# A change to a kernel

A Trainium2 kernel in raw Bass. Each change is traced through the code before it is run; then its result is given, and at the end why.

## The inputs

The reference program's inputs, by name, type and shape:

~~~text
x: float32 [2, 1024, 256]
ctx_1024: float32 [2, 77, 256]
mask_BxS2_if1: int32 [2, 77]
L0_attn_qW: float32 [4, 64, 64]
L0_attn_qb: float32 [4, 64]
L0_attn_kW: float32 [4, 64, 64]
L0_attn_kb: float32 [4, 64]
L0_attn_vW: float32 [4, 64, 64]
L0_attn_vb: float32 [4, 64]
L0_attn_oW: float32 [4, 64, 64]
L0_attn_ob: float32 [4, 64]
L0_attn_J: float32 [256]
L0_xattn_W0: float32 [256, 256]
L0_xattn_W1: float32 [256, 256]
L0_ffn_w1: float32 [8, 256, 1024]
L0_ffn_b1: float32 [8, 1024]
L0_ffn_w2: float32 [8, 1024, 256]
L0_ffn_b2: float32 [8, 256]
L1_attn_A_param: float32 [256]
L1_attn_B_vec: float32 [256]
L1_attn_C_vec: float32 [256]
L1_attn_D_vec: float32 [256]
L1_attn_W_proj: float32 [256, 256]
L1_attn_b_proj: float32 [256]
L1_attn_gamma: float32 [256]
L1_attn_beta: float32 [256]
L1_xattn_Wq: float32 [256, 256]
L1_xattn_bq: float32 [256]
L1_xattn_Wk: float32 [256, 256]
L1_xattn_bk: float32 [256]
L1_xattn_Wv: float32 [256, 256]
L1_xattn_bv: float32 [256]
L1_xattn_Wo: float32 [256, 256]
L1_xattn_bo: float32 [256]
L1_ffn_w_gate: float32 [768, 256]
L1_ffn_w_up: float32 [768, 256]
L1_ffn_w_down: float32 [256, 768]
~~~

## The kernel

This version passes the check below. Parts that the changes do not touch are left out, as marked.

~~~python
from contextlib import ExitStack
import concourse.bass as bass
import numpy as np
from concourse import mybir
F32 = mybir.dt.float32
F16 = mybir.dt.float16
BF16 = mybir.dt.bfloat16
I16 = mybir.dt.int16
U16 = mybir.dt.uint16
I32 = mybir.dt.int32
ACT = mybir.ActivationFunctionType
ALU = mybir.AluOpType
AX = mybir.AxisListType
MAXABS = bass.bass_isa.ReduceOp.absmax
P = 128
B, L, D = 2, 1024, 256
T = B * L // P
TB = T // B
KD = D // P
H, DH = 16, 16
NP = H // 2
UN = B * NP
NQ = 4
DQ = D // NQ
LC = 77
E, FF = 8, 1024
FT = FF // P
TE = T // E
# ... lines 29 to 43 left out
LN_A, LN_B, LN_C, LN_E, LN_F = 0, 8, 8 + G4, 8 + 3 * G4 + E, 9 + 4 * G4 + E
# ... lines 45 to 52 left out
HT = 13
# ... lines 54 to 79 left out
def decoder(nc, a, out):
    w_kept = nc.dram_tensor("w_kept", (P, 18, D), F32, kind="Internal").ap()
    with ExitStack() as ctx:
        sems = {}
        def sem(name):
            if name not in sems:
                sems[name] = ctx.enter_context(nc.semaphore(name))
            return sems[name]
        WORDS = 53200
        arena = ctx.enter_context(nc.sbuf_tensor("arena", [P, WORDS], F32))
        PS = ctx.enter_context(nc.psum_tensor("banks", [P, 8, 512], F32))
# ... lines 91 to 108 left out
        ident = keep(P)
# ... lines 110 to 126 left out
        vraw = keep(P)
        vecT = keep(E * FT + 6 * KD)
        b1T = vecT[:, 0:E * FT].rearrange("p (e k) -> p e k", e=E)
        convA, convB, convC, convD, bqT, bkT = (vecT[:, E * FT + KD * i:E * FT + KD * i + KD] for i in range(6))
# ... lines 131 to 146 left out
        Wmem = l0x(2, KD, D)
        WoRaw = Wmem[:, 0]
        vtmp = Wmem[:, 1]
        ctxv = l0x(B, D)
        ctxT = l0x(KD, B * LC)
        CWT = l0x(KD, 2, B * LC)
        Gm = l0x(B, LC)
        keepm = l0x(B * LC)
        maskb = l0x(B, LC, dt=BF16)
# ... lines 156 to 163 left out
        for _ in range(4):
            W1r.append(ring(KD, FF))
            W2r.append(ring(FT, D))
# ... lines 167 to 190 left out
        rden = [a5(NP, 4) for _ in range(2)]
# ... lines 192 to 196 left out
        hT = [mid(FT, TE * P) for _ in range(2)]
        b2b = mid(E, D)
# ... lines 199 to 204 left out
        ctxR = zz(B, KD, HEAD2 + LC + HEAD2)
        zz(B * KD * HC * LC - B * KD * (P + HEAD2))
# ... lines 207 to 209 left out
        Kbd = zz(KD, B, HC, LC)
        Vx = zz(B, KD, 2, P)
        zz(B * KD * 3 * P)
# ... lines 213 to 216 left out
        kTx = zz(B * LC)
        cb = at(28672, 28672 + 4 * LC * G4 + B * KD * HC * LC)
# ... lines 219 to 258 left out
        def bank(n, dt=F32):
            v = PS[:, n, :]
            return v if dt == F32 else v.bitcast(dt)
# ... lines 262 to 264 left out
        def _(sp):
# ... lines 266 to 269 left out
            for g in range(G4):
                sp.dma_start(X[:, 4 * g:4 * g + 4, :], xf[:, 4 * g:4 * g + 4, :]).then_inc(sem(f"x_in{g}"), 16)
                if g == 0:
                    for m, b in enumerate(("qb", "kb", "vb", "ob")):
                        sp.dma_start(braw[:, m].rearrange("p w o -> p (w o)"),
                                     row(a["L0_attn_" + b].rearrange("w o -> (w o)")).to_broadcast([P, D])).then_inc(sem("quat_b_in"), 16)
            sp.wait_ge(sem("ctx_zeroed"), 1)
            for b in range(B):
                sp.dma_start(ctxv[0:LC, b, :], a["ctx_1024"][b]).then_inc(sem("mem_in"), 16)
            sp.dma_start(vraw[0:E * FT], a["L0_ffn_b1"].rearrange("e (k p) -> (e k) p", p=P)).then_inc(sem("vec_in"), 16)
            for i, w in enumerate(("attn_A_param", "attn_B_vec", "attn_C_vec", "attn_D_vec", "xattn_bq", "xattn_bk")):
                sp.dma_start(vraw[E * FT + KD * i:E * FT + KD * i + KD], a["L1_" + w].rearrange("(k p) -> k p", p=P)).then_inc(sem("vec_in"), 16)
            for i in range(2):
                sp.dma_start(Wmem[:, i], a[f"L0_xattn_W{i}"].rearrange("(k p) d -> p k d", p=P)).then_inc(sem("mem_in"), 16)
            sp.dma_start(keepm.bitcast(I32), a["mask_BxS2_if1"].rearrange("b l -> (b l)").rearrange("(a n) -> a n", a=1)
                         .to_broadcast([P, B * LC])).then_inc(sem("mem_in"), 16)
# ... lines 286 to 319 left out
            for i, w in enumerate(("L1_attn_b_proj", "L1_attn_gamma", "L1_attn_beta", "L1_xattn_bo")):
                sp.dma_start(bc1[:, i], row(a[w]).to_broadcast([P, D])).then_inc(sem("l1_w_in"), 16)
            sp.dma_start(bvb, row(a["L1_xattn_bv"]).to_broadcast([P, D])).then_inc(sem("l1_w_in"), 16)
            sp.dma_start(b2b.rearrange("p e d -> p (e d)"), row(a["L0_ffn_b2"].rearrange("e d -> (e d)")).to_broadcast([P, E * D])).then_inc(sem("ffn_b_in"), 16)
            sp.wait_ge(sem("mem_cw"), KD)
# ... lines 325 to 342 left out
        def _(pool):
            pool.memset(ident, 0.0).then_inc(sem("const"), 1)
            pool.memset(ctxv.rearrange("p b d -> p (b d)"), 0.0).then_inc(sem("ctx_zeroed"), 1)
            pool.wait_ge(sem("const"), 1)
            pool.affine_select(out=ident, in_=ident, compare_op=ALU.not_equal, fill=1.0, base=0,
                               pattern=[[-1, P]], channel_multiplier=1).then_inc(sem("const"), 1)
            pool.wait_ge(sem("const"), 2)
            pool.tensor_copy(ident16, ident).then_inc(sem("const"), 1)
# ... lines 351 to 355 left out
            pool.memset(Gm.rearrange("p b l -> p (b l)"), 0.0).then_inc(sem("const"), 1)
            for w in range(2):
                pool.memset(VS[w].rearrange("p t h w -> p (t h w)"), 0.0).then_inc(sem("const"), 1)
            def ln_power(step, n, at=0):
                pool.wait_ge(sem("ln_stat"), step + 1)
                pool.tensor_scalar(veps[:, at:at + n], mv[:, at:at + n, 1], LN_EPS, None, ALU.add).then_inc(sem("ln_eps"), 1)
                pool.wait_ge(sem("ln_eps"), step + 1)
                pool.tensor_tensor(rstd[:, at:at + n], veps[:, at:at + n], expo[:, at:at + n], ALU.pow).then_inc(sem("ln_rstd"), 1)
            def low_part(t):
                pool.wait_ge(sem("qn"), t + 1)
                pool.wait_ge(sem("qk_hi"), t + 1)
                u0 = NP * (t // TB)
                src = qn[t % 2].rearrange("p m c d -> p m (c d)").rearrange("p m (u w) -> p m u w", u=NP)
                for m in range(2):
                    hi, lo = (QKH[:, m, u0:u0 + NP, t % TB, part, :] for part in range(2))
# ... lines 371 to 398 left out
            def late_low(t):
                pool.wait_ge(sem("qn"), t + 1)
                u0 = NP * (t // TB)
                src = qn[t % 2].rearrange("p m c d -> p m (c d)").rearrange("p m (u w) -> p m u w", u=NP)
                for m in range(2):
                    hi, lo = (QKH[:, m, u0:u0 + NP, t % TB, part, :] for part in range(2))
                    ins = pool.tensor_tensor(lo, src[:, m], hi, ALU.subtract)
                ins.then_inc(sem("qk_lo"), 1)
            def x_plus_bias(g):
                pool.wait_ge(sem("x_tr"), 4 * g + 4)
                pool.tensor_tensor(X[:, 4 * g:4 * g + 4, :], X[:, 4 * g:4 * g + 4, :],
                                   bq4[:, 3:4, :].to_broadcast([P, 4, D]), ALU.add).then_inc(sem("x_plus_bo"), 1)
# ... lines 411 to 434 left out
            def rows_kept(part, s, base, step, sign):
                for q in range(2):
                    v = vmask[:, part, 4 * q + s:4 * q + s + 1]
                    ins = pool.affine_select(out=v, in_=v, compare_op=ALU.is_ge, fill=0.0, base=base + step * q, pattern=[[1, 1]],
# ... lines 439 to 451 left out
            def x_plus_b2(e):
                pool.wait_ge(sem("xg_tr"), FFN_X + e // 2 + 1)
                pool.tensor_tensor(X[:, 2 * e:2 * e + 2, :], X[:, 2 * e:2 * e + 2, :],
                                   b2b[:, e:e + 1, :].to_broadcast([P, 2, D]), ALU.add).then_inc(sem("x_plus_b2"), 1)
# ... lines 456 to 459 left out
            def x_plus_bproj(g):
                pool.wait_ge(sem("ln_c"), 2 * g + 2)
                pool.tensor_tensor(XB3[g], X[:, 4 * g:4 * g + 4, :], bc1[:, 0:1, :].to_broadcast([P, 4, D]), ALU.add).then_inc(sem("x3_plus"), 1)
            def x_plus_beta(g):
                pool.tensor_tensor(XG[g], X[:, 4 * g:4 * g + 4, :], bc1[:, 2:3, :].to_broadcast([P, 4, D]), ALU.add).then_inc(sem("x3_plus"), 1)
            def x_plus_bo(g):
                pool.wait_ge(sem("xg_tr"), XA_N[g] + 1)
                pool.tensor_tensor(X[:, 4 * g:4 * g + 4, :], X[:, 4 * g:4 * g + 4, :],
                                   bc1[:, 3:4, :].to_broadcast([P, 4, D]), ALU.add).then_inc(sem("x_plus_box"), 1)
            def weights(n):
                pool.wait_ge(sem("xa_rs"), n + 1)
                pool.tensor_tensor(Ex[n % 4], Ex[n % 4], rdx[:, n % 4, :, None].to_broadcast([P, HC, LC]), ALU.mult).then_inc(sem("xa_w"), 1)
            for e in range(E - 2):
# ... lines 473 to 475 left out
                if e == 1:
                    for n in range(4, E):
# ... lines 478 to 489 left out
            ln_power(LN_CN[E - 2], 2, 4)
            pool.wait_ge(sem("ln_c"), E - 1)
# ... lines 492 to 495 left out
            for n in range(UX):
                if n + 2 < UX:
                    weights(n + 2)
                if n == 0:
                    ln_power(LN_CN[E - 1], 2, 4)
# ... lines 501 to 504 left out
                for step in XA_LN.get(n, ()):
                    ln_power(step, 4)
# ... lines 507 to 520 left out
        def _(act):
            act.dma_start(Jb, row(a["L0_attn_J"]).to_broadcast([P, D])).then_inc(sem("j_in"), 16)
# ... lines 523 to 536 left out
            def v_evac(t):
                act.wait_ge(sem("v_mm"), t + 1)
                act.activation(VV[:, NP * (t // TB):NP * (t // TB) + NP, t % TB, :],
                               bank(3 + 2 * (t % 2))[:, 0:D].rearrange("p (u w) -> p u w", u=NP), ACT.Copy).then_inc(sem("v_evac"), 1)
# ... lines 541 to 551 left out
            def high(t):
                act.wait_ge(sem("qn"), t + 1)
                u0 = NP * (t // TB)
                act.activation(QKH[:, :, u0:u0 + NP, t % TB, 0, :],
                               qn[t % 2].rearrange("p m c d -> p m (c d)").rearrange("p m (u w) -> p m u w", u=NP), ACT.Copy).then_inc(sem("qk_hi"), 1)
            act.wait_ge(sem("const"), 9)
            x_evac(0)
            for t in range(HT):
# ... lines 560 to 567 left out
                v_evac(t)
# ... lines 569 to 586 left out
            act.wait_ge(sem("mem_ctxT"), 1)
            act.wait_ge(sem("pv_done"), TB * UN)
            for b in range(B):
                rows = ctxT[:, :, LC * b:LC * b + LC]
# ... lines 591 to 604 left out
            def mem_exp(hop, s):
                t0, t1 = MEM_SETS[s]
                act.wait_ge(sem("mem_d"), MEM_AT[hop, s] + 1)
                for t in range(t0, t1):
                    at = 2 * LC * (t - t0) + LC * hop
# ... lines 610 to 643 left out
            act.wait_ge(sem("vec_T"), 1)
            act.activation(sc[:, 20:22], convA, ACT.Sigmoid).then_inc(sem("conv_a"), 1)
            xT_evac(FFN_X, 0)
            act.sem_inc(sem("ffn_h_free"), FT)
            def expert_gelu(e, slot, y_count):
                for f in range(FT):
# ... lines 650 to 793 left out
        def _(dve):
# ... lines 795 to 819 left out
            def mask():
                dve.wait_ge(sem("mem_in"), 16 * 5)
                link(dve.tensor_scalar(maskb.rearrange("p b l -> p (b l)"), keepm.bitcast(I32), 0.0, MASKED, ALU.is_equal, ALU.mult))
                dve.tensor_scalar(keepm, maskb.rearrange("p b l -> p (b l)"), 0.0, -1.0, ALU.is_equal, ALU.mult).then_inc(sem("mem_mask"), 1)
# ... lines 824 to 830 left out
            def normed(t):
# ... lines 832 to 836 left out
                dve.tensor_tensor(qn[t % 2], qk_sb[t], nrm[t % 2][:, :, None, :].to_broadcast([P, 2, NQ, DQ]), ALU.mult).then_inc(sem("qn"), 1)
            def low_part(t):
                dve.wait_ge(sem("qn"), t + 1)
                u0 = NP * (t // TB)
                src = qn[t % 2].rearrange("p m c d -> p m (c d)").rearrange("p m (u w) -> p m u w", u=NP)
                hi, lo = (QKH[:, :, u0:u0 + NP, t % TB, part, :] for part in range(2))
                link(dve.tensor_copy(hi, src))
                dve.tensor_tensor(lo, src, hi, ALU.subtract).then_inc(sem("qk_lo"), 1)
            def stage_queries(u):
                w = u % 2
                if u == NP:
# ... lines 848 to 862 left out
            def stage_values(u):
                w = u % 2
                if u == NP:
                    dve.wait_ge(sem("v_evac"), T)
                if u == 0:
                    dve.wait_ge(sem("j_exp"), 1)
                    dve.wait_ge(sem("const"), 9)
                    dve.wait_ge(sem("v_evac"), TB)
                    dve.tensor_scalar(bq4[:, 2], bq4[:, 2], ec, None, ALU.mult)
                    for v in range(2):
                        ins = dve.tensor_scalar(VS[v][:, :, :, DH:DH + 1], ones[:, 0:1, None, None].to_broadcast([P, TB, 2, 1]), ec, None, ALU.mult)
# ... lines 874 to 876 left out
                for h in range(2):
                    bias = bq4[:, 2, 2 * DH * (u % NP) + DH * h:2 * DH * (u % NP) + DH * h + DH]
                    ins = dve.scalar_tensor_tensor(VS[w][:, :, h, 0:DH], VV[:, u, :, DH * h:DH * h + DH], ec,
                                                   bias[:, None, :].to_broadcast([P, TB, DH]), ALU.mult, ALU.add)
                ins.then_inc(sem("vs"), 1)
            def quantised(n, part):
                s6 = slice(6 * n, 6 * n + 6)
                w = wq[:, s6].rearrange("p k (j i) -> p (k j) i", i=BLK)
                wi = wint[:, s6].rearrange("p k (j i) -> p (k j) i", i=BLK)
                s, r = (v[:, s6].rearrange("p k j -> p (k j)") for v in (wsc, wrc))
                if part == 0:
                    dve.wait_ge(sem(("w_gate_raw", "w_up_raw", "w_down_raw")[n]), 16)
                    link(dve.tensor_reduce(s, w, AX.X, ALU.max, apply_absolute_value=True))
                    link(dve.tensor_scalar(s, s, float(np.float32(1) / np.float32(7)), 1e-12, ALU.mult, ALU.max))
                elif part == 1:
                    link(dve.reciprocal(r, s))
                    link(dve.tensor_tensor(wi, w, r[:, :, None].to_broadcast([P, 48, BLK]), ALU.mult))
                else:
                    dve.tensor_tensor(w, wi, s[:, :, None].to_broadcast([P, 48, BLK]), ALU.mult).then_inc(sem("w_deq"), 1)
            def late_x(t):
                dve.wait_ge(sem("x_tr"), t + 1)
                dve.tensor_copy(xTs[t % 2], bank(7)[:, 0:D].rearrange("p (k n) -> p k n", k=KD)).then_inc(sem("xT"), 1)
            def late_biased(t):
                dve.wait_ge(sem("qk_mm"), t + 1)
                dve.tensor_tensor(qk_sb[t].rearrange("p m c d -> p (m c d)"), bank(7), bq4[:, 0:2].rearrange("p m d -> p (m d)"),
                                  ALU.add).then_inc(sem("qk_biased"), 1)
            def late_qn(t):
                y, v = nrm[t % 2].rearrange("p m d -> p (m d)"), n2[t % 2].rearrange("p m d -> p (m d)")
                w = sq[t % 2][:, 0:2 * DQ]
                dve.wait_ge(sem("n2"), t + 1)
                dve.wait_ge(sem("qk_lo"), t - 1)
                link(dve.tensor_scalar(v, v, 1.0 / QK_UP ** 2, QUAT_EPS / QK_UP ** 2, ALU.mult, ALU.add))
                link(dve.tensor_scalar(y.bitcast(I32), v.bitcast(I32), -0.5, float(RSQRT_SEED), ALU.mult, ALU.add))
                for _ in range(3):
                    link(dve.scalar_tensor_tensor(w, y, -0.5, y, ALU.mult, ALU.mult))
                    link(dve.tensor_tensor(w, w, v, ALU.mult))
                    link(dve.scalar_tensor_tensor(y, w, 1.5, y, ALU.add, ALU.mult))
                link(dve.tensor_tensor(qn[t % 2], qk_sb[t], nrm[t % 2][:, :, None, :].to_broadcast([P, 2, NQ, DQ]), ALU.mult))
                u0 = NP * (t // TB)
                dve.tensor_copy(QKH[:, :, u0:u0 + NP, t % TB, 0, :],
                                qn[t % 2].rearrange("p m c d -> p m (c d)").rearrange("p m (u w) -> p m u w", u=NP)).then_inc(sem("qn"), 1)
            def late_v(t):
                dve.wait_ge(sem("v_mm"), t + 1)
                dve.tensor_copy(VV[:, NP * (t // TB):NP * (t // TB) + NP, t % TB, :],
                                bank(7)[:, 0:D].rearrange("p (u w) -> p u w", u=NP)).then_inc(sem("v_evac"), 1)
            def stats(tiles, at=0):
                view, n = tiles
                for j in range(n):
                    ins = dve.bn_stats(bstat[:, at + j, :], view(j))
                link(ins)
                for j in range(n):
                    ins = dve.bn_aggr(mv[:, at + j, :], bstat[:, at + j, :])
                return ins
            def normalise(src, dst, n, at=0):
                for j in range(n):
                    ins = dve.tensor_scalar(dst(j), src(j), mv[:, at + j, 0:1], rstd[:, at + j:at + j + 1], ALU.subtract, ALU.mult)
                return ins
            def pair(q):
                t = TB * (q // 4) + q % 4
                return lambda j: X[:, t + 4 * j, :]
            def first_heads(q, part):
                dve.wait_ge(sem("o_tr"), 2 * q + part + 1)
                if part == 0 and q >= 2:
                    dve.wait_ge(sem("at_tr"), q - 1)
                o = bank(7).rearrange("p (u j w) -> p u j w", u=4, j=4)
                link(dve.reciprocal(rden0, o[:, :, :, DH]))
                for half in range(2):
                    ins = dve.tensor_tensor(ATT0[q % 2][:, half, P * part:P * part + P].rearrange("p (u h d) -> p u h d", u=4, h=2),
                                            o[:, :, half::2, 0:DH], rden0[:, :, half::2, None].to_broadcast([P, 4, 2, DH]), ALU.mult)
                link(ins)
                dve.sem_inc(sem("att"), 1)
            def first_turned(q):
                dve.wait_ge(sem("at_tr"), q + 1)
                dve.tensor_copy(OT0.rearrange("p h k n -> p (h k n)"), bank(7)).then_inc(sem("oT"), 1)
            def out_residual(r, b):
                t = TB * (r // 4) + r % 4
                dve.wait_ge(sem("wo_mm"), r + 1)
                dve.wait_ge(sem("x_plus_bo"), G4 if r >= 4 else 2)
                xv = X[:, t:t + 5:4, :]
                link(dve.tensor_tensor(xv, bank(b).rearrange("p (h d) -> p h d", h=2), xv, ALU.add))
                stats((pair(r), 2), 2 * (r % 2)).then_inc(sem("ln_stat"), 1)
# ... lines 958 to 963 stand in the diff
                    stage_keys(u + 1)
                    stage_values(u + 1)
                if 1 <= u <= 9:
                    quantised((u - 1) // 3, (u - 1) % 3)
                late = HT + u // 2
                if late < T and u % 2 == 0:
                    late_x(late)
                if late < T and u % 2 == 1:
                    late_biased(late)
                if u < HT - TB:
                    late_qn(TB + u)
                if u in (HT - TB, HT - TB + 1):
# ... lines 976 to 981 stand in the diff
                        if q >= 1:
                            out_norm(q - 1)
                        first_heads(q, 0)
                        first_heads(q, 1)
                    else:
                        first_turned(q)
                        out_residual(q, 7)
                dve.wait_ge(sem("pv_done"), TB * u + TB)
                dve.tensor_copy(OSB[:, u], bank(6)).then_inc(sem("o_evac"), 1)
                if u == HT - TB:
# ... lines 992 to 1012 stand in the diff
                    normed(TB - 1)
                if t == TB + 1:
                    low_part(TB - 1)
                    stage_queries(0)
                if t == TB + 2:
                    stage_keys(0)
                if t == TB + 3:
                    stage_values(0)
            for u in range(UN):
                attn_unit(u)
            for q in range(4, 8 + 3):
                if q < 8:
                    dve.wait_ge(sem("o_tr"), q + 5)
                    if q >= 6:
                        dve.wait_ge(sem("at_tr"), q - 1)
                    o = PS[:, 2 * (q % 2):2 * (q % 2) + 2, :].rearrange("p a b -> p (a b)").rearrange("p (u j w) -> p u j w", u=NP, j=4)
                    link(dve.reciprocal(rden[q % 2], o[:, :, :, DH]))
                    for half in range(2):
                        ins = dve.tensor_tensor(ATT[q % 2][:, half].rearrange("p (u h d) -> p u h d", u=NP, h=2),
                                                o[:, :, half::2, 0:DH], rden[q % 2][:, :, half::2, None].to_broadcast([P, NP, 2, DH]), ALU.mult)
                    ins.then_inc(sem("att"), 1)
                if q == 5:
                    out_norm(3)
                if 6 <= q < 8 + 2:
                    out_residual(q - 2, 6 + q % 2)
                if q >= 7:
                    out_norm(q - 3)
            def mem_lowest(hop, s):
                t0, t1 = MEM_SETS[s]
                dve.wait_ge(sem("mem_h" if hop else "mem_s"), s + 1)
                dve.tensor_reduce(memS[:, 0, t0:t1],
                                  bank(2 + s)[:, 0:2 * LC * (t1 - t0)].rearrange("p (j i l) -> p j i l", i=2, l=LC)[:, :, hop, :],
                                  AX.X, ALU.min).then_inc(sem("mem_d"), 1)
            def mem_weights(hop, s):
                t0, t1 = MEM_SETS[s]
                dve.wait_ge(sem("mem_e"), MEM_AT[hop, s] + 1)
                link(dve.reciprocal(memS[:, 2, t0:t1], memS[:, 1, t0:t1]))
                dve.tensor_tensor(memE[:, t0:t1, :], memE[:, t0:t1, :], memS[:, 2, t0:t1, None].to_broadcast([P, t1 - t0, LC]),
                                  ALU.mult).then_inc(sem("mem_w"), 1)
            def mem_summed(s):
                t0, t1 = MEM_SETS[s]
                dve.wait_ge(sem("mem_wtr"), MEM_AT[1, s] + 1)
                w = memT[0:LC, P * t0:P * t1]
                dve.tensor_tensor(w, bank(1)[0:LC, 0:P * (t1 - t0)], w, ALU.add).then_inc(sem("mem_wsum"), 1)
            def mem_residual(g):
                dve.wait_ge(sem("mem_o"), g + 1)
                xv = X[:, 4 * g:4 * g + 4, :]
                b0 = MEM_OUT[g][0]
                dve.scalar_tensor_tensor(xv.rearrange("p t d -> p (t d)"), xv.rearrange("p t d -> p (t d)"), 2.0,
                                         PS[:, b0:b0 + 2, :].rearrange("p a b -> p (a b)"), ALU.mult, ALU.add).then_inc(sem("mem_y"), 1)
            def mem_stats(g):
                dve.wait_ge(sem("mem_y"), g + 1)
                stats((lambda j: X[:, 4 * g + j, :], 4), 4 * (g % 2)).then_inc(sem("ln_stat"), 1)
            def mem_norm(g):
                dve.wait_ge(sem("ln_rstd"), LN_B + g + 1)
                view = lambda j: X[:, 4 * g + j, :]
                normalise(view, view, 4, 4 * (g % 2)).then_inc(sem("ln_b"), 1)
            mem_lowest(0, 0)
            mem_lowest(0, 1)
            mem_weights(0, 0)
            mem_lowest(0, 2)
            mem_weights(0, 1)
            mem_lowest(0, 3)
            mem_weights(0, 2)
            mem_lowest(1, 0)
            mem_weights(0, 3)
            mem_lowest(0, 4)
            mem_weights(1, 0)
            mem_lowest(1, 1)
            mem_weights(0, 4)
            mem_lowest(0, 5)
            mem_weights(1, 1)
            mem_summed(0)
            mem_weights(0, 5)
            mem_lowest(1, 2)
            mem_summed(1)
            mem_lowest(1, 3)
            mem_weights(1, 2)
            mem_weights(1, 3)
# ... lines 1092 to 1113 left out
            for c in range(KD):
                dve.wait_ge(sem("l1_k_mm"), 1)
                link(dve.tensor_scalar(kTx, bank(6)[:, D * c:D * c + B * LC], bkT[:, c:c + 1], -DH ** -0.5, ALU.add, ALU.mult))
                for h in range(HC):
                    ins = dve.tensor_scalar(Kbd[:, c, :, h, :], kTx.rearrange("p (b l) -> p b l", b=B), hmask[:, h:h + 1], None, ALU.mult)
                link(ins)
            dve.sem_inc(sem("l1_kv"), 1)
            def value_rows(i):
                dve.wait_ge(sem("l1_v_mm"), i + 1)
                v = vtmp.rearrange("p k d -> p (k d)").rearrange("p (b k h d) -> p b k h d", b=B, k=KD, h=HC)
                link(dve.tensor_tensor(vtmp, bank(V_BANK[i]).rearrange("p (b d) -> p b d", b=B), bvb[:, None, :].to_broadcast([P, B, D]), ALU.add))
                for b in range(B):
                    for k in range(KD):
                        ins = dve.tensor_tensor(Vx[:, b, k, i].rearrange("p (h d) -> p h d", h=HC), v[:, b, k],
                                                vmask[:, i, :, None].to_broadcast([P, HC, DH]), ALU.mult)
                link(ins)
                dve.sem_inc(sem("l1_kv"), 1)
            def powers():
                dve.wait_ge(sem("conv_a"), 1)
                for k in range(KD):
                    dve.memset(Apow[:, k, 0:1], 1.0)
                    ins = dve.tensor_tensor_scan(Apow[:, k, 1:L], sc[:, 20 + k:21 + k].to_broadcast([P, L - 1]),
                                                 ones.to_broadcast([P, L - 1]), 1.0, ALU.mult, ALU.mult)
# ... lines 1137 to 1141 left out
            def convolved(g, k, part):
# ... lines 1143 to 1145 left out
                if part == 0:
# ... lines 1147 to 1150 left out
                    link(dve.tensor_tensor_scan(r, ones.to_broadcast([P, 4 * P]), conv_z, carry[:, k:k + 1] if g % 2 else 0.0, ALU.mult, ALU.add))
# ... lines 1152 to 1198 left out
            def x_norm(step, g):
                dve.wait_ge(sem("ln_rstd"), step + 1)
# ... lines 1201 to 1207 left out
            for e in range(1, E - 2):
# ... lines 1209 to 1224 left out
            expert_stats(E - 2, 4)
            expert_norm(E - 2, 4)
# ... lines 1227 to 1273 left out
            expert_stats(E - 1, 4)
            lowest(4)
            expert_norm(E - 1, 4)
# ... lines 1277 to 1390 left out
                stats((lambda j: X[:, t + j, :], n), FINAL_AT[i]).then_inc(sem("ln_stat"), 1)
            def final_norm(i):
                t, n = FINAL[i]
                view = lambda j: X[:, t + j, :]
                dve.wait_ge(sem("ln_rstd"), LN_F + i + 1)
                normalise(view, view, n, FINAL_AT[i]).then_inc(sem("ln_f"), 1)
            for i in range(len(FINAL)):
                t = FINAL[i][0]
                final_sum(i)
                for q in range(t + 8, min(t + 12, T)) if t % 4 == 0 else ():
                    f_round(q)
                if t < T - 2:
                    final_norm(i)
            final_norm(len(FINAL) - 2)
            final_norm(len(FINAL) - 1)
        @block.tensor
        def _(pe):
            pe.wait_ge(sem("const"), 9)
            def x_turn(t):
                pe.wait_ge(sem(f"x_in{t // 4}"), 16)
                if t >= 2:
                    pe.wait_ge(sem("xT"), t - 1)
                for k in range(KD):
                    mm = pe.transpose(bank(t % 2)[:, P * k:P * k + P], X[:, t, P * k:P * k + P], ident)
                mm.then_inc(sem("x_tr"), 1)
            def project(t):
                pe.wait_ge(sem("xT"), t + 1)
                if t >= 2:
                    pe.wait_ge(sem("qk_biased"), t - 1)
                    pe.wait_ge(sem("v_evac"), t - 1)
                pb = 2 + 2 * (t % 2)
                for k in range(KD):
                    mm = pe.matmul(bank(pb), xTs[t % 2][:, k], Wq4[:, k, 0:2, :].rearrange("p m d -> p (m d)"), start=(k == 0), stop=(k == KD - 1))
                mm.then_inc(sem("qk_mm"), 1)
                for k in range(KD):
                    mm = pe.matmul(bank(pb + 1)[:, 0:D], xTs[t % 2][:, k], Wq4[:, k, 2, :], start=(k == 0), stop=(k == KD - 1))
                mm.then_inc(sem("v_mm"), 1)
            def scores(n):
                u, kt, half = n // (2 * TB), n // 2 % TB, n % 2
                if n % (2 * TB) == 0:
                    pe.wait_ge(sem("q_turned"), 16 * u + 16)
                    pe.wait_ge(sem("k_turned"), 16 * u + 16)
                if n >= 3:
                    pe.wait_ge(sem("exp_done"), n - 2)
                for h in range(2):
                    mm = pe.matmul(bank(2 * (n % 3) + h), KT[u % 2][64 * h:64 * h + 64, P * kt:P * kt + P],
                                   QT[u % 2][64 * h:64 * h + 64, 512 * half:512 * half + 512], start=True, stop=True)
                mm.then_inc(sem("qk_done"), 1)
            def values(u, kt):
                w = u % 2
                pe.wait_ge(sem("exp_done"), 2 * (TB * u + kt) + 2)
                if kt == 0:
                    pe.wait_ge(sem("vs"), u + 1)
                    if u >= 1:
                        pe.wait_ge(sem("o_evac"), u)
                for h in range(2):
                    for half in range(2):
                        j = 2 * h + half
                        mm = pe.matmul(PS[32 * j:32 * j + 32, 6, :], VS[w][:, kt, h, :], PT[kt % 2][:, half, h, :],
                                       start=(kt == 0), stop=(kt == TB - 1))
                mm.then_inc(sem("pv_done"), 1)
            def late_turn(t):
                pe.wait_ge(sem("v_evac"), t)
                for k in range(KD):
                    mm = pe.transpose(bank(7)[:, P * k:P * k + P], X[:, t, P * k:P * k + P], ident)
                mm.then_inc(sem("x_tr"), 1)
            def late_project(t, k, m):
                x = xTs[t % 2]
                if m == 0 and k == 0:
                    pe.wait_ge(sem("xT"), t + 1)
                if m == 2 and k == 0:
                    pe.wait_ge(sem("qk_biased"), t + 1)
                c = D * (m % 2)
                mm = pe.matmul(bank(7)[:, c:c + D], x[:, k], Wq4[:, k, m, :], start=(k == 0), stop=(k == KD - 1))
                if k == KD - 1 and m >= 1:
                    mm.then_inc(sem(("qk_mm", "v_mm")[m - 1]), 1)
            def first_turn(q, part):
                if part:
                    pe.wait_ge(sem("att"), 2 * q + 1)
# ... lines 1470 to 1476 stand in the diff
                mm.then_inc(sem("o_tr"), 1)
            def first_att_turn(q):
                pe.wait_ge(sem("att"), 2 * q + 2)
                for n in range(4):
                    mm = pe.transpose(bank(7)[:, P * n:P * n + P], ATT0[q % 2][:, n // 2, P * (n % 2):P * (n % 2) + P], ident)
                mm.then_inc(sem("at_tr"), 1)
            def first_proj(q, half, k):
                if half == 0 and k == 0:
                    pe.wait_ge(sem("oT"), q + 1)
                mm = pe.matmul(bank(7)[:, D * half:D * half + D], OT0[:, half, k], Wq4[:, k, 3, :], start=(k == 0), stop=(k == KD - 1))
                if half == 1 and k == KD - 1:
                    mm.then_inc(sem("wo_mm"), 1)
            def first_out(q, step):
                if step in (0, 5):
                    first_turn(q, step // 5)
                if step == 9:
# ... lines 1493 to 1498 stand in the diff
                        if n < 2 * TB * UN:
                            scores(n)
                    late, step = HT + u // 2, TB * (u % 2) + kt
                    if late < T and step == 0:
                        late_turn(late)
# ... lines 1504 to 1509 stand in the diff
            pe.wait_ge(sem("quat_w"), 1)
            pe.wait_ge(sem("quat_w_upper"), 1)
            for t in range(HT):
# ... lines 1513 to 1543 stand in the diff
                scores(n)
            for u in range(UN):
                attn_unit(u)
            def out_turn(q):
                b, i = q // 4, q % 4
                if q == 4:
                    pe.wait_ge(sem("o_evac"), UN)
                if q >= 6:
                    pe.wait_ge(sem("att"), q + 3)
                for n in range(NP):
                    mm = pe.transpose(PS[:, 2 * (q % 2) + n // 4, P * (n % 4):P * (n % 4) + P], OSB[:, NP * b + n, P * i:P * i + P], ident)
                mm.then_inc(sem("o_tr"), 1)
            def att_turn(q):
                pe.wait_ge(sem("att"), q + 5)
                if q >= 6:
                    pe.wait_ge(sem("oT"), q - 1)
                for n in range(4):
                    mm = pe.transpose(bank(4 + q % 2)[:, P * n:P * n + P], ATT[q % 2][:, n // 2, P * (n % 2):P * (n % 2) + P], ident)
                mm.then_inc(sem("at_tr"), 1)
            def out_proj(q):
                pe.wait_ge(sem("oT"), q + 1)
                if q == 5:
                    pe.wait_ge(sem("ln_stat"), LN_A + 4)
                if q >= 6:
                    pe.wait_ge(sem("ln_stat"), LN_A + q - 1)
                for half in range(2):
                    for k in range(KD):
                        mm = pe.matmul(bank(6 + q % 2)[:, D * half:D * half + D], OT[q % 2][:, half, k], Wq4[:, k, 3, :], start=(k == 0), stop=(k == KD - 1))
                mm.then_inc(sem("wo_mm"), 1)
            out_turn(4)
            for q in range(4, 8 + 1):
                if q + 1 < 8:
                    out_turn(q + 1)
                if q < 8:
                    att_turn(q)
                if q >= 5:
                    out_proj(q - 1)
            def x_group_turn(ready, n, turn, g, b0=0, lag=0):
                pe.wait_ge(sem(ready), n)
                if turn > lag:
                    pe.wait_ge(sem("xgT"), turn - lag)
                for k in range(KD):
                    for j in range(4):
                        mm = pe.transpose(bank(b0 + k)[:, P * j:P * j + P], X[:, 4 * g + j, P * k:P * k + P], ident)
                mm.then_inc(sem("xg_tr"), 1)
            def l1_turn(n):
                pe.wait_ge(sem("l1_w_in"), 16 * 9)
                if n == 4:
                    pe.wait_ge(sem("l1_wo_in"), 16)
                if n == 2:
                    pe.wait_ge(sem("mem_wT"), NS)
                if n >= 3:
                    pe.wait_ge(sem("l1_wT"), n)
                src = l1raw[n] if n < 4 else WoRaw
                for k in range(KD):
                    for m in range(KD):
                        mm = pe.transpose(bank(L1_BANK[n])[:, D * k + P * m:D * k + P * m + P], src[:, m, P * k:P * k + P], ident)
                mm.then_inc(sem("l1_wtr"), 1)
            def mem_scores(s):
                t0, t1 = MEM_SETS[s]
                b, cols = t0 // TB, 2 * LC * (t1 - t0)
                pe.wait_ge(sem("xgT"), MEM_X + (t1 - 1) // 4 + 1)
                if s in (2, 3):
                    pe.wait_ge(sem("l1_wT"), s - 1)
                if s >= 4:
                    pe.wait_ge(sem("ln_stat"), LN_A + s + 3)
                if s == 0:
                    pe.wait_ge(sem("magic"), 2)
                pe.matmul(bank(2 + s)[:, 0:cols].rearrange("p (n l) -> p n l", l=LC), ones_b[0:1, :],
                          maskb[0:1, b:b + 1, :].to_broadcast([1, 2 * (t1 - t0), LC]), start=True, stop=False)
                for t in range(t0, t1):
                    o = bank(2 + s)[:, 2 * LC * (t - t0):2 * LC * (t - t0) + 2 * LC].rearrange("p (i l) -> p i l", i=2)
                    for k in range(KD):
                        mm = pe.matmul(o, XT[:, k, P * t:P * t + P], CWT[:, k, :, LC * b:LC * b + LC], start=False,
                                       stop=(t == t1 - 1 and k == KD - 1))
                mm.then_inc(sem("mem_s"), 1)
            def mem_hop(s):
                t0, t1 = MEM_SETS[s]
                pe.wait_ge(sem("mem_g"), 1)
                pe.wait_ge(sem("mem_wT"), s + 1)
                for t in range(t0, t1):
                    at = 2 * LC * (t - t0) + LC
                    mm = pe.matmul(bank(2 + s)[:, at:at + LC], memT[0:LC, P * t:P * t + P], Gm[0:LC, t0 // TB, :], start=False, stop=True, skip_group_check=True)
                mm.then_inc(sem("mem_h"), 1)
            def mem_turn(hop, s):
                t0, t1 = MEM_SETS[s]
                pe.wait_ge(sem("mem_w"), MEM_AT[hop, s] + 1)
                if s == 0:
                    pe.wait_ge(sem("xgT"), MEM_X + G4)
                else:
                    pe.wait_ge(sem("mem_wsum" if hop else "mem_wT"), s)
                for t in range(t0, t1):
                    mm = pe.transpose(bank(hop)[0:LC, P * (t - t0):P * (t - t0) + P], memE[:, t, :], ident)
                mm.then_inc(sem("mem_wtr"), 1)
            def mem_output(g):
# ... lines 1639 to 1644 left out
                for j in range(4):
                    mm = pe.matmul(PS[:, b0 + j // 2, D * (j % 2):D * (j % 2) + D], memT[0:LC, P * (4 * g + j):P * (4 * g + j) + P],
                                   ctxv[0:LC, g // 2, :], start=True, stop=True)
# ... lines 1648 to 1684 left out
            def context_keys():
                pe.wait_ge(sem("mem_y"), G4 - 1)
                for c in range(KD):
                    for k in range(KD):
                        mm = pe.matmul(bank(6)[:, D * c:D * c + B * LC], WkT[:, k, P * c:P * c + P], ctxT[:, k, :], start=(k == 0), stop=(k == KD - 1))
                mm.then_inc(sem("l1_k_mm"), 1)
            def context_values(i):
                pe.wait_ge(sem("ctx_rep"), B)
                if i == 1:
                    pe.wait_ge(sem("l1_kv"), 1)
                for b in range(B):
# ... lines 1696 to 1706 left out
            def hidden(e):
# ... lines 1708 to 1710 left out
                for f in range(FT):
# ... lines 1712 to 1717 left out
            def output(e, tiles=range(TE)):
# ... lines 1719 to 1723 left out
                if e == E - 1:
# ... lines 1725 to 1727 left out
                for j in tiles:
                    for f in range(FT):
                        mm = pe.matmul(bank(Y_BANK[e])[:, D * j:D * j + D], hT[e % 2][:, f, P * j:P * j + P], W2r[r][:, f, :],
                                       start=(f == 0), stop=(f == FT - 1))
# ... lines 1732 to 1761 left out
            def x_turn4(g):
# ... lines 1763 to 1771 left out
                for k in range(KD):
                    for j in range(4):
                        mm = pe.transpose(bank(6 + k)[:, P * j:P * j + P], X[:, 4 * g + j, P * k:P * k + P], ident)
# ... lines 1775 to 1781 left out
            def xa_scores(n):
# ... lines 1783 to 1786 left out
                if n == 0:
                    pe.wait_ge(sem("ffn_h_free"), FT * (E + 1))
# ... lines 1789 to 1795 left out
            def p_turn(n):
# ... lines 1797 to 1799 left out
                else:
                    pe.wait_ge(sem("ffn_y_free"), E + 1)
                    pe.wait_ge(sem("proj_y"), 3)
                e = Ex[n % 4].rearrange("p h l -> p (h l)")
                for c in range(HP):
                    pe.transpose(bank(4)[:, P * c:P * c + P], e[:, P_AT[c]:P_AT[c] + P], ident)
                pe.transpose(bank(5)[0:64, 0:P], e[:, SEAM:SEAM + 64], ident)
                at = SEAM + HP * LC
                mm = pe.matmul(bank(5)[64:128, 0:P], e[:, at:at + 64], ident, start=True, stop=True)
# ... lines 1809 to 1838 left out
            def wq_turn(n):
# ... lines 1840 to 1845 left out
                for j in range(4):
# ... lines 1847 to 1853 left out
                    mm = pe.transpose(bank(n % 2)[:, P * j:P * j + P], src, ident)
# ... lines 1855 to 1883 left out
            for n in range(1, UX):
# ... lines 1885 to 1892 left out
                if n == 2:
                    pe.wait_ge(sem("proj_y"), 3)
                    x_group_turn("ln_c", E, CONV_N[3], 3, b0=6)
# ... lines 1896 to 1912 left out
            def x_top():
                pe.wait_ge(sem("x_amax"), 1)
                pe.transpose(bank(2)[0:1, 0:P], sc[:, 0:1], ident).then_inc(sem("x_amax_row"), 1)
# ... lines 1916 to 1939 left out
            for n in range(WARMING):
                pe.matmul(bank(7)[:, 0:D], ident, wdT[:, n % IC, :], start=True, stop=True)
# ... lines 1942 to 1959 left out
def kernel(**inputs):
# ... lines 1961 to 1968 left out
    out = nc.dram_tensor("out_x", (B, L, D), F32, kind="ExternalOutput").ap()
# ... lines 1970 to 1972 left out
~~~

## The check

Each version is built for the chip and then run in the instruction-level simulator with its race detector on. The run must end, and the outputs must be finite and agree with the reference within bounds. A version can fail by a data race, a semaphore race, a deadlock, NaN or inf, wrong values, a read of memory that it has not written, or a refusal by the build. The simulator fills memory that was never written with NaN and refuses most reads of bytes that still belong to an earlier tile.

## Change 1, to the kernel above

~~~diff
--- before.py
+++ after.py
@@ -958,6 +958,20 @@
             def out_norm(r):
                 dve.wait_ge(sem("ln_rstd"), LN_A + r + 1)
                 normalise(pair(r), pair(r), 2, 2 * (r % 2)).then_inc(sem("ln_a"), 1)
+            def context_turned():
+                mask()
+                dve.wait_ge(sem("mem_ctx_tr"), 1)
+                dve.tensor_copy(ctxT, bank(7)[:, 0:KD * B * LC].rearrange("p (k l) -> p k l", k=KD)).then_inc(sem("mem_ctxT"), 1)
+                dve.wait_ge(sem("vec_tr"), 1)
+                dve.tensor_copy(vecT, bank(7)[:, KD * B * LC:KD * B * LC + E * FT + 6 * KD]).then_inc(sem("vec_T"), 1)
+            def context_hops(k):
+                dve.wait_ge(sem("mem_mask"), 1)
+                dve.wait_ge(sem("mem_cw_mm"), k + 1)
+                dve.tensor_tensor(CWT[:, k], bank(7)[:, 0:2 * B * LC].rearrange("p (i l) -> p i l", i=2),
+                                  keepm[:, None, :].to_broadcast([P, 2, B * LC]), ALU.mult).then_inc(sem("mem_cw"), 1)
+            def context_gram():
+                dve.wait_ge(sem("mem_g_mm"), 1)
+                dve.tensor_copy(Gm[0:LC], bank(7)[0:LC, 0:B * LC].rearrange("p (b l) -> p b l", b=B)).then_inc(sem("mem_g"), 1)
             def attn_unit(u):
                 if u + 1 < UN:
                     stage_queries(u + 1)
@@ -976,6 +990,12 @@
                     late_qn(HT if u == HT - TB else T - 1)
                 if late < T and u % 2 == 1:
                     late_v(late)
+                if u == NP - 2:
+                    context_turned()
+                    context_hops(0)
+                if u == NP - 1:
+                    context_hops(1)
+                    context_gram()
                 if u >= NP:
                     q = (u - NP) // 2
                     if u % 2 == 0:
@@ -992,21 +1012,6 @@
                     late_qn(T - 2)
             for t in range(HT):
                 biased(t)
-                if t == 4:
-                    mask()
-                    dve.wait_ge(sem("mem_ctx_tr"), 1)
-                    dve.tensor_copy(ctxT, bank(6)[:, 0:KD * B * LC].rearrange("p (k l) -> p k l", k=KD)).then_inc(sem("mem_ctxT"), 1)
-                    dve.wait_ge(sem("vec_tr"), 1)
-                    dve.tensor_copy(vecT, bank(7)[:, 0:E * FT + 6 * KD]).then_inc(sem("vec_T"), 1)
-                if t == 6:
-                    dve.wait_ge(sem("mem_mask"), 1)
-                    for k in range(KD):
-                        dve.wait_ge(sem("mem_cw_mm"), k + 1)
-                        dve.tensor_tensor(CWT[:, k], bank(6 + k)[:, 0:2 * B * LC].rearrange("p (i l) -> p i l", i=2),
-                                          keepm[:, None, :].to_broadcast([P, 2, B * LC]), ALU.mult).then_inc(sem("mem_cw"), 1)
-                if t == 8:
-                    dve.wait_ge(sem("mem_g_mm"), 1)
-                    dve.tensor_copy(Gm[0:LC], bank(6)[0:LC, 0:B * LC].rearrange("p (b l) -> p b l", b=B)).then_inc(sem("mem_g"), 1)
                 if 2 <= t <= TB:
                     normed(t - 2)
                 if t == TB:
@@ -1470,7 +1475,7 @@
                 elif q:
                     pe.wait_ge(sem("ln_stat"), LN_A + q)
                 else:
-                    pe.wait_ge(sem("v_evac"), T)
+                    pe.wait_ge(sem("mem_g"), 1)
                     pe.wait_ge(sem("o_evac"), NP)
                 for n in range(4):
                     mm = pe.transpose(bank(7)[:, P * n:P * n + P], OSB[:, 4 * part + n, P * q:P * q + P], ident)
@@ -1493,6 +1498,41 @@
                     first_att_turn(q)
                 if 11 <= step < 15:
                     first_proj(q, (step - 11) // 2, (step - 11) % 2)
+            def context_turn():
+                pe.wait_ge(sem("mem_in"), 16 * 5)
+                pe.wait_ge(sem("v_evac"), T)
+                for k in range(KD):
+                    for b in range(B):
+                        mm = pe.transpose(bank(7)[:, B * LC * k + LC * b:B * LC * k + LC * b + LC], ctxv[0:LC, b, P * k:P * k + P], ident[0:LC, 0:LC])
+                mm.then_inc(sem("mem_ctx_tr"), 1)
+                pe.wait_ge(sem("vec_in"), 16 * 7)
+                nv = E * FT + 6 * KD
+                pe.transpose(bank(7)[:, KD * B * LC:KD * B * LC + nv], vraw[0:nv, :], ident[0:nv, 0:nv]).then_inc(sem("vec_tr"), 1)
+            def context_hop(k, hop):
+                if hop == 0:
+                    pe.wait_ge(sem("mem_cw") if k else sem("vec_T"), 1)
+                    pe.wait_ge(sem("mem_ctxT"), 1)
+                for m in range(KD):
+                    mm = pe.matmul(bank(7)[:, B * LC * hop:B * LC * hop + B * LC], Wmem[:, hop, m, P * k:P * k + P], ctxT[:, m, :],
+                                   start=(m == 0), stop=(m == KD - 1))
+                if hop == 1:
+                    mm.then_inc(sem("mem_cw_mm"), 1)
+            def context_gram():
+                pe.wait_ge(sem("mem_cw"), KD)
+                for b in range(B):
+                    for k in range(KD):
+                        mm = pe.matmul(bank(7)[0:LC, LC * b:LC * b + LC], ctxT[:, k, LC * b:LC * b + LC], CWT[:, k, 1, LC * b:LC * b + LC],
+                                       start=(k == 0), stop=(k == KD - 1))
+                mm.then_inc(sem("mem_g_mm"), 1)
+            def context_step(step):
+                if step == 0:
+                    context_turn()
+                if step in (4, 5):
+                    context_hop(0, step - 4)
+                if step in (9, 10):
+                    context_hop(1, step - 9)
+                if step == 13:
+                    context_gram()
             def attn_unit(u):
                 for kt in range(TB):
                     for n in range(2 * (TB * u + kt) + 3, 2 * (TB * u + kt) + 5):
@@ -1504,6 +1544,8 @@
                     values(u, kt)
                     if late < T and step in SPREAD:
                         late_project(late, *SPREAD[step])
+                    if NP - 2 <= u < NP:
+                        context_step(step)
                     if u >= NP:
                         first_out((u - NP) // 2, TB * (u % 2) + kt)
             x_turn(0)
@@ -1513,31 +1555,6 @@
                 if t + 1 < HT:
                     x_turn(t + 1)
                 project(t)
-                if t == 3:
-                    pe.wait_ge(sem("mem_in"), 16 * 5)
-                    for k in range(KD):
-                        for b in range(B):
-                            mm = pe.transpose(bank(6)[:, B * LC * k + LC * b:B * LC * k + LC * b + LC], ctxv[0:LC, b, P * k:P * k + P], ident[0:LC, 0:LC])
-                    mm.then_inc(sem("mem_ctx_tr"), 1)
-                    pe.wait_ge(sem("vec_in"), 16 * 7)
-                    nv = E * FT + 6 * KD
-                    pe.transpose(bank(7)[:, 0:nv], vraw[0:nv, :], ident[0:nv, 0:nv]).then_inc(sem("vec_tr"), 1)
-                if t == 5:
-                    pe.wait_ge(sem("mem_ctxT"), 1)
-                    pe.wait_ge(sem("vec_T"), 1)
-                    for k in range(KD):
-                        for hop in range(2):
-                            for m in range(KD):
-                                mm = pe.matmul(bank(6 + k)[:, B * LC * hop:B * LC * hop + B * LC], Wmem[:, hop, m, P * k:P * k + P], ctxT[:, m, :],
-                                               start=(m == 0), stop=(m == KD - 1))
-                        mm.then_inc(sem("mem_cw_mm"), 1)
-                if t == 7:
-                    pe.wait_ge(sem("mem_cw"), KD)
-                    for b in range(B):
-                        for k in range(KD):
-                            mm = pe.matmul(bank(6)[0:LC, LC * b:LC * b + LC], ctxT[:, k, LC * b:LC * b + LC], CWT[:, k, 1, LC * b:LC * b + LC],
-                                           start=(k == 0), stop=(k == KD - 1))
-                    mm.then_inc(sem("mem_g_mm"), 1)
             pe.wait_ge(sem("qk_biased"), HT)
             pe.wait_ge(sem("v_evac"), HT)
             for n in range(3):
~~~

### Trace

1. The diff, hunk by hunk.
 - DVE gains `context_turned`, `context_hops`, `context_gram`. They read bank 7 and write ctxT, vecT, CWT and Gm, with semaphores mem_ctx_tr, mem_ctxT, vec_tr, vec_T, mem_cw_mm, mem_cw, mem_g_mm, mem_g.
 - DVE `attn_unit` calls them at u = 6 and u = 7.
 - The DVE head loop loses the same work at t = 4, 6, 8, which used banks 6 and 7.
 - `first_turn(0, 0)` waits for mem_g 1 instead of v_evac T.
 - PE gains `context_turn`, `context_hop`, `context_gram`, `context_step`, all on bank 7.
 - PE `attn_unit` calls `context_step(step)` when `NP - 2 <= u < NP`.
 - The PE head loop loses its blocks at t = 3, 5, 7.

2. Is bank 7 free when the new work begins? `late = HT + u // 2` gives 13, 13, 14, 14, 15, 15 for u = 0..5 and 16 for u = 6, 7, so no late turn or projection falls in units 6 and 7. The last user is `late_v(15)` at DVE u = 5, which brings v_evac to 16. `context_turn` has `pe.wait_ge(sem("v_evac"), T)`, T = 16. Entry to the bank is ordered.

3. Is the exit ordered? `first_turn(0, 0)` at u = 8 waits for mem_g 1, raised by the copy of Gm out of bank 7. That copy follows the CWT reads on DVE, and PE reached the gram only through mem_cw = KD. The dropped v_evac wait is implied, because the earlier `context_turn` on PE made it.

4. Input counts. mem_in receives two ctxv loads, two Wmem loads and one keepm load, 5 × 16 = 80, and both waiters ask for 80. vec_in receives 1 + 6 loads, 112, and PE asks for 16*7. const 9 is awaited at the start of PE, which includes ident. The operands are those of the removed blocks, apart from bank and column.

5. Column extents. The context transposes fill KD*B*LC = 2*2*77 = 308 columns: b = 0, k = 0 at 0..76 up to k = 1, b = 1 at 231..307. nv = 64 + 12 = 76, so the vector transpose takes 308..383, below 512. Hops fill 0..307 and the gram fills 0..153 on 77 partitions. Nothing leaves the 2 KiB bank.

6. Can PE and DVE wait on each other? PE steps are `TB * (u % 2) + kt`, so unit 6 has steps 0..7 and unit 7 has 8..15.
 - Unit 6, kt 0: transposes, raising mem_ctx_tr and vec_tr. DVE unit 6 runs `late_qn(15)` first, then reads them.
 - kt 4, 5: hops for k = 0 need vec_T 1 and mem_ctxT 1, both raised by DVE in `context_turned`; mem_cw_mm becomes 1. DVE raises mem_cw to 1 before its pv_done 56 wait, which PE meets at kt 7.
 - kt 6: scores(112) needs q_turned 128, staged by DVE at the top of unit 6, before any context wait.
 - Unit 7, kt 1, 2: hops for k = 1 need mem_cw 1 and make mem_cw_mm 2. kt 5: the gram needs mem_cw 2. DVE then finishes before its pv_done 64 wait.
 - scores(128) at kt 6 of unit 7 needs staging done at the top of DVE unit 7. No cycle appears between the two engines.

7. SP has `sp.wait_ge(sem("mem_cw"), KD)`, which is now met only in unit 7. Whether the copies that raise q_turned and k_turned stand before or after it lies in omitted lines 286 to 319 or 325 to 342. Nothing printed shows a cycle, so no verdict rests there.

8. Now the hand-off inside `context_turn`. PE issues four transposes into bank 7, then `mm.then_inc(sem("mem_ctx_tr"), 1)`, then `pe.wait_ge(sem("vec_in"), 16 * 7)`, then `pe.transpose(bank(7)[:, KD * B * LC:KD * B * LC + nv], ...)`. DVE does `dve.wait_ge(sem("mem_ctx_tr"), 1)` and `dve.tensor_copy(ctxT, bank(7)[:, 0:KD * B * LC]...)`, and only afterwards waits for vec_tr. Is the vector transpose ordered against the ctxT copy?

9. Candidates. vec_in is raised by DMAs, not by DVE, and does not depend on the copy. PE does not wait for mem_ctxT before the fifth transpose; that wait stands first in `context_hop`, four steps later. DVE does not wait for vec_tr before the ctxT copy. So once mem_ctx_tr is 1, a PE write and a DVE read of bank 7 are both free to run. The read covers columns 0..307 on all 128 partitions; the write covers 308..383 on all 128 partitions. The bytes are disjoint, yet bank and quadrants are the same. The Trainium skill page on PSUM says a TensorE write and a VectorE read in one bank and one 32-partition quadrant collide even at disjoint columns, and that guarding must be by bank and quadrant, not by address.

10. The removed blocks did not have this pair: the context transposes went to `bank(6)` and the vector transpose to `bank(7)`. Elsewhere on bank 7 the late path is careful: `late_project` with m = 2 first waits for qk_biased t + 1, and `first_turn` part 1 waits for att 2q + 1.

11. Could timing hide it? DVE enters unit 6 with staging of unit 7, `late_qn(15)` and `mask()` before its read, so PE may finish the fifth transpose first. That is a matter of duration; no semaphore makes it so.

12. The other pairs in the bank. Both hops complete before mem_cw_mm rises, and the next k waits for mem_cw. The first hop waits for vec_T, which follows the ctxT copy on DVE too. The gram waits for mem_cw 2 before it rewrites columns 0..153. These close.

13. Forecast. Deadlock is excluded between PE and DVE and stays only an unseen possibility on SP. Values and extents agree. The remaining fault is the unordered same-bank pair in steps 8 and 9, the vector transpose against the ctxT copy, which a race detector that works by bank should report. A chance remains that the two never overlap in time and the detector lets disjoint columns go.

Verdict before the run: it fails with a data race (chance of passing: 27 in 100).

### Result

The version failed with a data race.

~~~text
PsumBankConflict: PSUM bank conflict (core 0): DVE READ(banks) and the earlier PE WRITE(banks) both use PSUM bank 7, partitions 0-31, and nothing orders them: the earlier instruction is PE instruction #505 and engine DVE is only synchronized with PE instructions through #504.
Prior Instruction I-5272 :  PE Matmult wait:S[vec_in]>=112 out=[dt.float32@banks_set+3892:[[4096, 128], [1, 76]]] in=[dt.float32@arena_set+4096:[[53200, 76], [1, 76]], dt.float32@arena_set+4570:[[53200, 76], [1, 128]]] start_tensor_calc=True stop_tensor_calc=True is_transpose=True tile_size=(128, 128) tile_position=(0, 0)  update:S[vec_tr]++1
Current Instruction I-2988 : DVE TensorCopy wait:S[mem_ctx_tr]>=1 out=[dt.float32@arena_set+11656:[[53200, 128], [1, 308]]] in=[dt.float32@banks_set+3584:[[4096, 128], [1, 308]]]  update:S[mem_ctxT]++1
~~~

## Trying a fix

Steps 8 and 9 found this: PE #505 is the vector transpose that raises vec_tr, while mem_ctx_tr orders DVE only through #504. DVE must await vec_tr before its 308-column read of bank 7; a PE wait on mem_ctxT would stall attention.

~~~diff
--- before.py
+++ after.py
@@ -962,6 +962,6 @@
                 mask()
                 dve.wait_ge(sem("mem_ctx_tr"), 1)
+                dve.wait_ge(sem("vec_tr"), 1)
                 dve.tensor_copy(ctxT, bank(7)[:, 0:KD * B * LC].rearrange("p (k l) -> p k l", k=KD)).then_inc(sem("mem_ctxT"), 1)
-                dve.wait_ge(sem("vec_tr"), 1)
                 dve.tensor_copy(vecT, bank(7)[:, KD * B * LC:KD * B * LC + E * FT + 6 * KD]).then_inc(sem("vec_T"), 1)
             def context_hops(k):
~~~

Both transposes now precede both DVE reads, and the next PE write to bank 7 waits for vec_T. No cycle is added: between mem_ctx_tr and vec_tr PE waits only for vec_in, which DMAs raise to 112. No count or space changes. The risk is a second fault hidden behind this one, such as a left-out line that reuses the operands' memory or an SP order that depends on the later mem_cw. Chance of passing: 78 in 100.

The patched version passed the check.

The run confirms that DVE's wait for `vec_tr` before the ctxT copy closes the reported pair, and that no second fault showed in the simulator; the patched version was not run on a chip. It cures the fault. The copy now also waits for the `vec_in` loads, and `mem_ctx_tr` no longer gates anything alone. "DVE must await vec_tr" is too strong: PE could wait for `mem_ctxT`. "would stall attention" was not timed.

## Why change 1 failed

The rule is in the Trainium skill, PSUM page: TensorE and VectorE may not use one bank and 32-partition quadrant at once, even in disjoint columns. Before the change separate banks kept the two accesses apart, so `mem_ctx_tr` alone was enough.

On a chip, an overlap in time raises `PSUM_COLLISION` and mostly returns wrong data to the read; whether the two overlap there was not run.

The trace in hindsight. The forecast was right. Steps 8 and 9 decided it, and they hold. Step 7 left the order around SP's `mem_cw` wait to left-out lines; the patched version keeps the context hops in units 6 and 7, so its pass settles that doubt for the simulator. Step 13 doubted whether disjoint columns would be reported; they were. Step 11's timing question stays open for a chip.

To carry over. When results that had separate PSUM banks are packed into one, check every pair of accesses by different engines to the same bank and quadrant, even in other columns: something must order one before the other. Here a TensorE write may be ordered before the VectorE read or held until after it.
